# A change to a kernel

A Trainium2 kernel in raw Bass. Each change is traced through the code before it is run; then its result is given, and at the end why.

## The inputs

From the reference program:

~~~python
kernel_name = 'mk_early_fusion_d1_tok_img1024_r4_a51727'
~~~

The reference program's inputs, by name, type and shape:

~~~text
x: float32 [16, 3, 96, 96]
txt: float32 [16, 77, 256]
L0_tok_W: float32 [256, 768]
L0_tok_b: float32 [256]
L0_tok_pos_embd: float32 [1, 36, 256]
L0_attn_ln_gamma: float32 [256]
L0_attn_ln_beta: float32 [256]
L0_attn_W_in: float32 [256, 1160]
L0_attn_b_in: float32 [1160]
L0_attn_A_log: float32 [8]
L0_attn_D_skip: float32 [8]
L0_attn_dt_bias: float32 [8]
L0_attn_W_out: float32 [512, 256]
L0_attn_b_out: float32 [256]
L0_ffn_Wr: float32 [8, 256]
L0_ffn_br: float32 [8]
L0_ffn_W1: float32 [8, 1024, 256]
L0_ffn_b1: float32 [8, 1024]
L0_ffn_W2: float32 [8, 256, 1024]
L0_ffn_b2: float32 [8, 256]
L0_ffn_gamma: float32 [256]
L0_ffn_beta: float32 [256]
~~~

## The kernel

This version passes the check below. Parts that the changes do not touch are left out, as marked.

~~~python
from contextlib import ExitStack
import numpy as np
import concourse.bass as bass
from concourse import mybir
F32 = mybir.dt.float32
BF16 = mybir.dt.bfloat16
U32 = mybir.dt.uint32
ALU = mybir.AluOpType
ACT = mybir.ActivationFunctionType
AXIS_X = mybir.AxisListType.X
BATCH, IMG, TXT, DIM = 16, 36, 77, 256
LEN = IMG + TXT
TOK = BATCH * LEN
PATCH = 768
INNER, STATE, HEADS, HEAD = 512, 64, 8, 64
PROJ = 2 * INNER + 2 * STATE + HEADS
EXPERTS, HIDDEN = 8, 1024
EPS = 1e-5
P = 128
KP = PATCH // P
KD = DIM // P
KI = INNER // P
KF = HIDDEN // P
TOP = 2
TILES = (TOP * TOK + EXPERTS * (P - 1)) // P
MOST = -(-TOK // P) - 1
WSIZE = KD * HIDDEN + KF * DIM
BIAS_ROWS = EXPERTS * (HIDDEN + DIM) // P
W_FIRST = 2
HALVES = 2
HH = HIDDEN // HALVES
KH = HH // P
CHUNKS = 4
PER = BATCH // CHUNKS
HALF = BATCH * IMG // 2
HPB = 4
RING = 2
RT_PICKED = 6
DM = 17
C_Z, C_X, C_BC, C_DT = 0, INNER, 2 * INNER, 2 * INNER + 2 * STATE
def build(nc, d, out):
    with ExitStack() as ctx:
        def sem(name):
            return ctx.enter_context(nc.semaphore(name))
        top = [16512]
        def place(name, shape, dt=F32, at=None):
            size = 4
            for n in shape[1:]:
                size *= n
            size = -(-size // 32) * 32
            where = top[0] if at is None else at[0]
            t = nc.alloc_sbuf_tensor_at(name, list(shape), dt, offset=where)
            if at is None:
                top[0] += size
            else:
                at[0] += size
            return t
        ident = place("ident", [P, P])
        iota8 = place("iota8", [LEN, BATCH * EXPERTS])
        zeros = place("zeros", [P, DIM])
        rowmask = place("rowmask", [LEN, 1])
        fgam = place("fgam", [LEN, DIM])
# ... lines 63 to 67 left out
        bdt = place("bdt", [LEN, HEADS])
        exp_a = place("exp_a", [LEN, HEADS])
        wr = place("wr", [P, KD, EXPERTS])
        mhalf = place("mhalf", [LEN, BATCH])
        stats = place("stats", [LEN, BATCH * 6])
        mv = place("mv", [LEN, BATCH * 2])
        mv2 = place("mv2", [LEN, BATCH * 2])
        ve = place("ve", [LEN, BATCH])
        rstd = place("rstd", [LEN, BATCH])
        rstd2 = place("rstd2", [LEN, BATCH])
        dt_all = place("dt_all", [LEN, BATCH * HEADS])
        dec_all = place("dec_all", [LEN, BATCH * HEADS])
        logit = place("logit", [LEN, BATCH * EXPERTS])
        mx8 = place("mx8", [LEN, BATCH * 8])
        ix8 = place("ix8", [LEN, BATCH * 8], U32)
        t128 = [place(f"t128_{i}", [LEN, BATCH * HEADS]) for i in range(6)]
        t16 = [place(f"t16_{i}", [LEN, BATCH]) for i in range(6)]
        small = place("small", [LEN, MOST + TILES])
        before = place("before", [LEN, 2 * LEN])
        grid = place("grid", [LEN, TILES * EXPERTS])
        r8 = [place(f"r8_{i}", [LEN, EXPERTS]) for i in range(7)]
        tile_row = place("tile_row", [LEN, TILES])
        tile_slot = place("tile_slot", [LEN, TILES], U32)
        placef = [place(f"placef{i}", [LEN, BATCH]) for i in range(TOP)]
        place_of = [place(f"place_of{i}", [LEN, BATCH], U32) for i in range(TOP)]
# ... lines 93 to 95 left out
        hn_all = place("hn_all", [LEN, BATCH * DIM])
        h_all = place("h_all", [LEN, BATCH * DIM])
        delta = place("delta", [LEN, HPB * LEN])
        bx = place("bx", [LEN, INNER])
        bz = place("bz", [LEN, INNER])
        posb = place("posb", [IMG, DIM])
        tokb = place("tokb", [IMG, DIM])
        bout = place("bout", [LEN, DIM])
        phase = top[0]
        a = [phase]
        xs_all = place("xs_all", [LEN, BATCH * INNER], at=a)
        sz_all = place("sz_all", [LEN, BATCH * INNER], at=a)
        s_all = place("s_all", [LEN, BATCH * LEN], at=a)
        w_out = place("w_out", [P, KI, DIM], at=a)
        work = a[0]
        a = [work]
        w_in = place("w_in", [P, KD, PROJ], at=a)
        nslot = [place(f"nslot{i}", [LEN, DIM], at=a) for i in range(RING)]
        nt = [place(f"nt{i}", [P, KD, LEN], at=a) for i in range(RING)]
        bct = [place(f"bct{i}", [P, LEN], at=a) for i in range(RING)]
        ct = [place(f"ct{i}", [STATE, LEN], at=a) for i in range(RING)]
        zt = [place(f"zt{i}", [LEN, INNER], at=a) for i in range(RING)]
        work_top = a[0]
        b = [phase]
        bsrc = place("bsrc", [BIAS_ROWS, P], at=b)
        bres = [place(f"bres{i}", [BIAS_ROWS, P], at=b) for i in range(2)]
        bpart = [place(f"bpart{i}", [BIAS_ROWS, P], BF16, at=b) for i in range(3)]
        patch = place("patch", [P, KP, BATCH * IMG], at=b)
# ... lines 124 to 126 left out
        decs = [place(f"decs{i}", [LEN, HEADS], at=a) for i in range(RING)]
        dtx = [place(f"dtx{i}", [LEN, INNER], at=a) for i in range(RING)]
        xsd = [place(f"xsd{i}", [LEN, INNER], at=a) for i in range(RING)]
        gm = [place(f"gm{i}", [LEN, HEADS * LEN], at=a) for i in range(RING)]
        yb = [place(f"yb{i}", [LEN, INNER], at=a) for i in range(RING)]
        yt = [place(f"yt{i}", [P, KI, LEN], at=a) for i in range(RING)]
        tslot = [place(f"tslot{i}", [LEN, DIM], at=a) for i in range(RING)]
# ... lines 134 to 152 left out
        bank = [ctx.enter_context(nc.psum_tensor(f"bank{i}", [P, 512], F32)) for i in range(6)]
        pair = ctx.enter_context(nc.psum_tensor("pair", [P, 2, 512], F32))
        bank += [pair[:, 0, :], pair[:, 1, :]]
        xg = nc.dram_tensor("xg", [TILES * P, DIM], F32).ap()
        yg = nc.dram_tensor("yg", [TILES * P, DIM], F32).ap()
        h_dram = nc.dram_tensor("h_dram", [LEN, BATCH * DIM], F32).ap()
        u_dram = nc.dram_tensor("u_dram", [LEN, BATCH * DIM], F32).ap()
        bparts = nc.dram_tensor("bparts", [3, EXPERTS * (HIDDEN + DIM)], BF16).ap()
        settled = sem("settled")
        ld_tok, ld_h, ld_proj, ld_ssm, ld_row = (sem(n) for n in ("ld_tok", "ld_h", "ld_proj", "ld_ssm", "ld_row"))
        emb_mm, emb_sb, img_t, img_rows = (sem(n) for n in ("emb_mm", "emb_sb", "img_t", "img_rows"))
        ln, pw, res_done, bdt_done, expa_done = (sem(n) for n in ("ln", "pw", "res_done", "bdt_done", "expa_done"))
        ns_done, t_done, nt_done, bc_mm, dt_mm, xs_mm, z_mm, s_mm = (
            sem(n) for n in ("ns_done", "t_done", "nt_done", "bc_mm", "dt_mm", "xs_mm", "z_mm", "s_mm"))
        bc_ev, c_ev, dt_ev, xs_ev, z_ev, sz_done, s_ev = (
            sem(n) for n in ("bc_ev", "c_ev", "dt_ev", "xs_ev", "z_ev", "sz_done", "s_ev"))
        dm, em, dec_done, mixed = (sem(n) for n in ("dm", "em", "dec_done", "mixed"))
        decs_done, prep_done, b_mm, scan_done, g_done, y_mm, ya_done, y2_done, t4_mm, yt_done, o_mm, h1_done = (
            sem(n) for n in ("decs_done", "prep_done", "b_mm", "scan_done", "g_done", "y_mm", "ya_done", "y2_done", "t4_mm",
                             "yt_done", "o_mm", "h1_done"))
        st_done, ag_done, ve_done, pow_done, tg_done, t2_mm, tc_done, tt_done, l_mm, lg_done, mxd, mi_done = (
            sem(n) for n in ("st_done", "ag_done", "ve_done", "pow_done", "tg_done", "t2_mm", "tc_done", "tt_done",
                             "l_mm", "lg_done", "mxd", "mi_done"))
        rt, rt_exp, rt_cnt, table_done, places_done, zero_set, zero_out, placed = (
            sem(n) for n in ("rt", "rt_exp", "rt_cnt", "table_done", "places_done", "zero_set", "zero_out", "placed"))
        ld_bias, bias_step, bias_out, bias_in = (sem(n) for n in ("ld_bias", "bias_step", "bias_out", "bias_in"))
        w_ld = [sem(f"w_ld{e}") for e in range(EXPERTS)]
# ... lines 180 to 184 left out
        block = ctx.enter_context(nc.Block())
        def settle(eng):
            eng.sem_inc(settled, 1)
        def cols(b, n=DIM):
            return bass.ds(b * n, n)
        def pairs(eng, first, last, body):
            n = (last - first) // 2
            with eng.Fori(0, n) as p:
                for s in range(2):
                    body(p * 2 + (first + s), (first + s) % 2)
            for b in range(first + 2 * n, last):
                body(b, b % 2)
        def skewed(eng, stages, count=BATCH, peel=0):
            lo, hi = min(lag for lag, _ in stages), max(lag for lag, _ in stages)
            first, last = max(hi, peel), count + lo
            if (last - first) % 2:
                last -= 1
            def turn(n, parity):
                for lag, f in stages:
                    if not isinstance(n, int) or 0 <= n - lag < count:
                        f(n - lag, (parity - lag) % 2)
            for n in range(lo, first):
                turn(n, n % 2)
            with eng.Fori(0, (last - first) // 2) as p:
                for s in range(2):
                    turn(p * 2 + (first + s), (first + s) % 2)
            for n in range(last, count + hi):
                turn(n, n % 2)
        @block.sync
        def _(sp):
            sp.dma_start(patch[:, :, :], d["patch"]).then_inc(ld_tok, 16)
            sp.dma_start(w_tok[:, :, :], d["w_tok"]).then_inc(ld_tok, 16)
            sp.dma_start(ident[:, :], d["ident"]).then_inc(ld_tok, 16)
            sp.dma_start(h_all[IMG:LEN, :].rearrange("p (b c) -> p b c", b=BATCH),
                         d["txt"].rearrange("b t c -> t b c")).then_inc(ld_h, 16)
            sp.dma_start(w_in[:, :, :], d["w_in"]).then_inc(ld_proj, 16)
            sp.dma_start(b_bc[:, :], d["b_bc"]).then_inc(ld_proj, 16)
            sp.dma_start(gam_t[:, :], d["gam_t"]).then_inc(ld_proj, 16)
            sp.dma_start(bet_t[:, :], d["bet_t"]).then_inc(ld_proj, 16)
            sp.dma_start(delta[:, :], d["delta"]).then_inc(ld_ssm, 16)
            sp.dma_start(w_out[:, :, :], d["w_out"]).then_inc(ld_ssm, 16)
            sp.dma_start(wr[:, :, :], d["wr"]).then_inc(ld_ssm, 16)
            sp.dma_start(iota8[:, :], d["iota8"]).then_inc(ld_ssm, 16)
            sp.dma_start(small[:, :], d["small"].partition_broadcast(LEN)).then_inc(ld_ssm, 16)
            sp.dma_start(before[:, :], d["before"]).then_inc(ld_ssm, 16)
            sp.wait_ge(zero_set, 1)
            sp.dma_start(xg.rearrange("(a p) n -> p a n", p=P),
                         zeros[:, :].unsqueeze(1).to_broadcast([P, TILES, DIM])).then_inc(zero_out, 16)
            for i in range(3):
                sp.wait_ge(bias_step, 2 * i + 1)
                sp.dma_start(bparts[i:i + 1, :].rearrange("o (r c) -> (o r) c", c=P), bpart[i][:, :]
                             ).then_inc(bias_out, 16)
            sp.wait_ge(bias_out, 48)
            sp.dma_start(bias3[:, :, :], bparts.rearrange("i (e n) -> i e n", e=EXPERTS)).then_inc(bias_in, 16)
            def keep(b, s):
                sp.wait_ge(tc_done, b + (1 + RING))
                settle(sp)
                sp.dma_start(u_dram[:, cols(b)], hn_all[:, cols(b)]).then_inc(kept, 16)
                sp.dma_start(h_dram[:, cols(b)], h_all[:, cols(b)]).then_inc(kept, 16)
            pairs(sp, 0, BATCH, keep)
            sp.sem_inc(x_in, 16)
            sp.sem_inc(y_out, 16 * RING)
            sp.wait_ge(placed, 16 * TOP * BATCH)
            sp.wait_ge(kept, 32 * BATCH)
            def load_rows(i, s):
                sp.wait_ge(xc_mm, i + 1)
                sp.wait_ge(x_in, i * 16 + 16)
                settle(sp)
                sp.dma_start(xrow[s][:, :], xg[bass.ds(i * P, P), :]).then_inc(x_in, 16)
            def store_rows(i, s):
                sp.wait_ge(yr_ev, i + 2)
                sp.wait_ge(y_out, i * 16 + 16 * RING)
                settle(sp)
                sp.dma_start(yg[bass.ds(i * P, P), :], yrow[s][:, :]).then_inc(y_out, 16)
            skewed(sp, [(-2, load_rows), (1, store_rows)], TILES)
            dst = out.rearrange("b t c -> t b c")
            for c in range(CHUNKS):
                sp.wait_ge(fin, (c + 1))
                sp.dma_start(dst[:, 4 * c:4 * c + 4, :],
                             h_end[:, c * 4 * DIM:(c + 1) * 4 * DIM].rearrange("p (b c) -> p b c", b=4)
                             ).then_inc(out_done, 16)
            sp.wait_ge(out_done, 16 * CHUNKS)
        @block.tensor
        def _(pe):
# ... lines 269 to 284 left out
            for s in (t_done, s_mm):
                pe.sem_inc(s, RING)
            pe.wait_ge(img_rows, BATCH // 2)
            pe.wait_ge(ld_proj, 64)
            def turn_rows(b, s):
                pe.wait_ge(ns_done, b + 1)
                pe.wait_ge(nt_done, b + 1)
                for k in range(KD):
                    mm = pe.transpose(bank[s][:, k * P:k * P + LEN], nslot[s][:, k * P:(k + 1) * P],
                                      ident[0:LEN, 0:LEN])
                mm.then_inc(t_done, 1)
            def project(b, s, ahead=True):
                pe.wait_ge(nt_done, b + 1 + RING)
                pe.wait_ge(bc_ev, b + 1)
                for k in range(KD):
                    mm = pe.matmul(bank[2][:, 0:LEN], w_in[:, k, C_BC:C_DT], nt[s][:, k, :],
                                   start=(k == 0), stop=(k == KD - 1))
                mm.then_inc(bc_mm, 1)
                pe.wait_ge(s_ev, b + 1)
                for k in range(KD):
                    mm = pe.matmul(bank[3][0:LEN, 256:256 + HEADS], nt[s][:, k, :], w_in[:, k, C_DT:PROJ],
                                   start=(k == 0), stop=(k == KD - 1))
                mm.then_inc(dt_mm, 1)
                pe.wait_ge(xs_ev, b + 1)
                for k in range(KD):
                    mm = pe.matmul(bank[4][0:LEN, :], nt[s][:, k, :], w_in[:, k, C_X:C_BC],
                                   start=(k == 0), stop=(k == KD - 1))
                mm.then_inc(xs_mm, 1)
                if ahead:
                    turn_rows(b + 1, 1 - s)
                pe.wait_ge(z_ev, b + 1)
                for k in range(KD):
                    mm = pe.matmul(bank[5][0:LEN, :], nt[s][:, k, :], w_in[:, k, C_Z:C_X],
                                   start=(k == 0), stop=(k == KD - 1))
                mm.then_inc(z_mm, 1)
                pe.wait_ge(c_ev, b + 1)
                pe.wait_ge(dt_ev, b + 1)
                pe.matmul(bank[3][0:LEN, 0:LEN], bct[s][0:STATE, :], ct[s][:, :],
                          start=True, stop=True).then_inc(s_mm, 1)
            turn_rows(0, 0)
            pairs(pe, 0, BATCH - 2, project)
            project(BATCH - 2, 0)
            project(BATCH - 1, 1, ahead=False)
            pe.wait_ge(ld_ssm, 96)
            for s in (b_mm, y_mm, t4_mm, t2_mm, o_mm, l_mm):
                pe.sem_inc(s, RING)
            pe.wait_ge(s_ev, BATCH + 1)
            pe.wait_ge(dt_ev, BATCH)
            pe.wait_ge(xs_ev, BATCH + 1)
            pe.wait_ge(z_ev, BATCH + 1)
            pe.wait_ge(bc_ev, BATCH + 1)
            def spread_decays(b, s):
                pe.wait_ge(decs_done, b + 1)
                pe.wait_ge(scan_done, b + 1)
                for h in range(HEADS):
                    mm = pe.transpose(pair[0:LEN, h // HPB, h % HPB * LEN:(h % HPB + 1) * LEN],
                                      decs[s][:, h:h + 1].to_broadcast([LEN, LEN]), ident[0:LEN, 0:LEN])
                mm.then_inc(b_mm, 1)
            def turn_target(b, s):
                pe.wait_ge(tg_done, b + 1)
                pe.wait_ge(tt_done, b + 1)
                for k in range(KD):
                    mm = pe.transpose(bank[3][:, k * P:k * P + LEN], tslot[s][:, k * P:(k + 1) * P],
                                      ident[0:LEN, 0:LEN])
                mm.then_inc(t2_mm, 1)
            def mix(b, s):
                pe.wait_ge(g_done, b + 1)
                pe.wait_ge(prep_done, b + 1)
                pe.wait_ge(ya_done, b + 2)
                for h in range(HEADS):
                    mm = pe.matmul(bank[0][0:LEN, h * HEAD:(h + 1) * HEAD], gm[s][:, h * LEN:(h + 1) * LEN],
                                   dtx[s][:, h * HEAD:(h + 1) * HEAD], start=True, stop=True)
                mm.then_inc(y_mm, 1)
            def project_out(b, s):
                pe.wait_ge(yt_done, b + 1 + 1)
                pe.wait_ge(h1_done, b + 1)
                for k in range(KI):
                    mm = pe.matmul(bank[2][0:LEN, 0:DIM], yt[s][:, k, :], w_out[:, k, :],
                                   start=(k == 0), stop=(k == KI - 1))
                mm.then_inc(o_mm, 1)
            def logits(b, s):
                pe.wait_ge(tt_done, b + 1 + 1)
                pe.wait_ge(lg_done, b + 1)
                for k in range(KD):
                    mm = pe.matmul(bank[4][0:LEN, 0:EXPERTS], tt[s][:, k, :], wr[:, k, :],
                                   start=(k == 0), stop=(k == KD - 1))
                mm.then_inc(l_mm, 1)
            def turn_gated(b, s):
                pe.wait_ge(y2_done, b + 1)
                pe.wait_ge(yt_done, b + 1)
                for k in range(KI):
                    mm = pe.transpose(bank[1][:, k * P:k * P + LEN], yb[s][:, k * P:(k + 1) * P],
                                      ident[0:LEN, 0:LEN])
                mm.then_inc(t4_mm, 1)
# ... lines 379 to 391 left out
            def turn_x(i, s):
                pe.wait_ge(x_in, i * 16 + 32)
                pe.wait_ge(xc_ev, i + 1)
                for k in range(KD):
                    mm = pe.transpose(bank[0][:, k * P:(k + 1) * P], xrow[s][:, k * P:(k + 1) * P], ident[:, :])
                mm.then_inc(xc_mm, 1)
            expert_of = [None, None]
            def look_up(product):
                def stage(i, s):
                    expert_of[product] = pe.value_load(tile_slot[0:1, bass.ds(i, 1)], min_val=0, max_val=EXPERTS - 1)
                return stage
# ... lines 403 to 419 left out
            def turn_hidden(half):
                def stage(i, s):
                    pe.wait_ge(h_ev, i * HALVES + (half + 1 + HALVES))
                    pe.wait_ge(hc_ev, i * HALVES + (half + 1))
                    for k in range(KH):
                        at = (half * KH + k) * P
                        mm = pe.transpose(bank[3 + half][:, k * P:(k + 1) * P], hrow[s][:, at:at + P], ident[:, :])
                    mm.then_inc(hc_mm, 1)
                return stage
# ... lines 429 to 443 left out
        def _(act):
            act.dma_start(posb[:, :], d["pos"]).then_inc(ld_h, 16)
            act.dma_start(tokb[:, :], d["tok_b"].partition_broadcast(IMG)).then_inc(ld_h, 16)
            act.dma_start(bout[:, :], d["b_out"].partition_broadcast(LEN)).then_inc(ld_row, 16)
            act.dma_start(rows8[:, :], d["rows8"].partition_broadcast(LEN)).then_inc(ld_row, 16)
            act.dma_start(bx[:, :], d["b_x"].partition_broadcast(LEN)).then_inc(ld_row, 16)
            act.dma_start(bz[:, :], d["b_z"].partition_broadcast(LEN)).then_inc(ld_row, 16)
            act.dma_start(rowmask[:, :], d["rowmask"]).then_inc(ld_row, 16)
            act.dma_start(fgam[:, :], d["f_gam"].partition_broadcast(LEN)).then_inc(ld_row, 16)
# ... lines 453 to 459 left out
            act.wait_ge(ld_row, 112)
            act.activation(exp_a[:, :], rows8[:, 2 * HEADS:3 * HEADS], ACT.Exp).then_inc(expa_done, 1)
            act.sem_inc(nt_done, RING)
            for s in (bc_ev, s_ev):
                act.sem_inc(s, 1)
            act.wait_ge(ld_proj, 64)
            def norm_t(b, s):
                act.wait_ge(t_done, b + 1 + RING)
                act.wait_ge(s_mm, b + 1)
                for k in range(KD):
                    i = act.activation(nt[s][:, k, :], bank[s][:, k * P:k * P + LEN], ACT.Identity,
                                       bias=bet_t[:, k:k + 1], scale=gam_t[:, k:k + 1])
                i.then_inc(nt_done, 1)
            def evacuate(b, s, ahead=True):
                act.wait_ge(bc_mm, b + 1)
                act.wait_ge(s_mm, b + 1)
                act.activation(bct[s][:, :], bank[2][:, 0:LEN], ACT.Identity, bias=b_bc[:, 0:1]).then_inc(bc_ev, 1)
                act.wait_ge(bc_ev, b + 1 + 1)
                act.activation(ct[s][:, :], bct[s][STATE:P, :], ACT.Copy).then_inc(c_ev, 1)
                if ahead:
                    norm_t(b + 1, 1 - s)
                act.wait_ge(s_mm, b + 1 + RING)
                settle(act)
                act.activation(s_all[:, bass.ds(b * LEN, LEN)], bank[3][0:LEN, 0:LEN], ACT.Copy).then_inc(s_ev, 1)
                act.wait_ge(z_ev, b + 1 + 1)
                settle(act)
                act.activation(sz_all[:, cols(b, INNER)], zt[s][:, :], ACT.Silu).then_inc(sz_done, 1)
            act.sem_inc(sz_done, RING)
            norm_t(0, 0)
            pairs(act, 0, BATCH - 2, evacuate)
            evacuate(BATCH - 2, 0)
            evacuate(BATCH - 1, 1, ahead=False)
            act.wait_ge(dm, 2)
            act.activation(t128[2][:, :], t128[0][:, :], ACT.Exp).then_inc(em, 1)
            act.wait_ge(dm, DM)
            act.activation(dec_all[:, :], t128[3][:, :], ACT.Exp, bias=rowmask[:, 0:1], scale=-1.0).then_inc(dec_done, 1)
            for s in (tt_done, yt_done):
                act.sem_inc(s, 1)
            act.sem_inc(tc_done, RING)
            def keep_target(b, s):
                act.wait_ge(tg_done, b + 1)
                settle(act)
                act.activation(hn_all[:, cols(b)], tslot[s][:, :], ACT.Copy).then_inc(tc_done, 1)
                act.wait_ge(t2_mm, b + 1 + RING)
                act.wait_ge(l_mm, b + 1)
                act.activation(tt[s][:, :, :], bank[3][:, 0:KD * P].rearrange("p (k c) -> p k c", k=KD)[:, :, 0:LEN],
                               ACT.Copy).then_inc(tt_done, 1)
            def gated_t(b, s):
                act.wait_ge(t4_mm, b + 1 + RING)
                act.wait_ge(o_mm, b + 1)
                act.activation(yt[s][:, :, :], bank[1][:, :].rearrange("p (k c) -> p k c", k=KI)[:, :, 0:LEN],
                               ACT.Copy).then_inc(yt_done, 1)
            def slot_decays(b, s):
                act.wait_ge(b_mm, b + 1)
                settle(act)
                act.activation(decs[s][:, :], dec_all[:, cols(b, HEADS)], ACT.Copy).then_inc(decs_done, 1)
            act.wait_ge(dec_done, 1)
            act.wait_ge(s_mm, BATCH + RING)
            act.wait_ge(sz_done, BATCH + RING)
            act.wait_ge(z_ev, BATCH + 1)
            skewed(act, [(2, gated_t), (-1, slot_decays), (4, keep_target)])
            act.wait_ge(rt, 1)
            act.activation(t16[1][:, :], t16[0][:, :], ACT.Exp).then_inc(rt_exp, 1)
            def load_expert(e):
                act.dma_start(w_all[:, EXPERTS - 1 - e, :], d["experts"][e]).then_inc(w_ld[e], 16)
            act.wait_ge(mixed, 1)
            for e in range(W_FIRST):
                load_expert(e)
            def load_next(i, s):
                if isinstance(i, int) and i + W_FIRST < EXPERTS:
                    load_expert(i + W_FIRST)
            act.sem_inc(h_ev, HALVES)
            def relu(half):
                def stage(i, s):
                    act.wait_ge(h_mm, i * HALVES + (half + 1 + HALVES * RING))
                    act.wait_ge(hc_mm, i * HALVES + HALVES)
                    act.activation(hrow[s][:, half * HH:(half + 1) * HH], bank[1 + half][:, :],
                                   ACT.Relu).then_inc(h_ev, 1)
                return stage
            skewed(act, [(0, relu(0)), (0, relu(1)), (0, load_next)], TILES, peel=EXPERTS - W_FIRST)
            shift = t16[0]
            for b in range(BATCH):
# ... lines 542 to 544 left out
                act.activation(u_end[:, at], u_end[:, at], ACT.Identity, bias=shift[:, b:b + 1],
                               scale=rstd[:, b:b + 1]).then_inc(tail_norm, 1)
        @block.vector
        def _(dve):
            dve.memset(mhalf[:, :], -0.5).then_inc(ln, 1)
            dve.memset(zeros[:, :], 0.0).then_inc(zero_set, 1)
            dve.memset(ones3[:, :], 1.0)
            dve.wait_ge(ld_h, 48)
            dve.tensor_tensor(posb[:, :], posb[:, :], tokb[:, :], ALU.add).then_inc(ln, 1)
            dve.wait_ge(ln, 2)
            for g in range(BATCH // 2):
                dve.wait_ge(img_t, g + 1)
                dve.tensor_tensor(h_all[0:IMG, 2 * g * DIM:(2 * g + 2) * DIM].rearrange("p (b c) -> p b c", b=2),
                                  bank[4 + g % 4][0:IMG, :].rearrange("p (b c) -> p b c", b=2),
                                  posb[:, :].unsqueeze(1).to_broadcast([IMG, 2, DIM]),
                                  ALU.add).then_inc(img_rows, 1)
            dve.wait_ge(img_rows, BATCH // 2)
            def mean_var(rows, out_mv, base):
                with dve.Fori(0, BATCH) as b:
                    dve.bn_stats(stats[:, bass.ds(b * 6, 6)], rows[:, cols(b)]).then_inc(ln, 1)
                dve.wait_ge(ln, base + BATCH)
                for b in range(BATCH):
                    dve.bn_aggr(out_mv[:, 2 * b:2 * b + 2], stats[:, 6 * b:6 * b + 6]).then_inc(ln, 1)
                dve.wait_ge(ln, base + 2 * BATCH)
                dve.tensor_scalar(ve[:, :], out_mv[:, 1:2 * BATCH:2], EPS, None, ALU.add).then_inc(ln, 1)
                return base + 2 * BATCH + 1
            dve.wait_ge(ld_bias, 16)
            for i, rest in enumerate((bsrc, *bres)):
                dve.tensor_copy(bpart[i][:, :], rest[:, :]).then_inc(bias_step, 1)
                if i < 2:
                    dve.wait_ge(bias_step, 2 * i + 1)
                    dve.tensor_tensor(bres[i][:, :], rest[:, :], bpart[i][:, :], ALU.subtract).then_inc(bias_step, 1)
                    dve.wait_ge(bias_step, 2 * i + 2)
            n = mean_var(h_all, mv, 2)
            dve.wait_ge(pw, 1)
            with dve.Fori(0, BATCH) as b:
                dve.tensor_scalar(hn_all[:, cols(b)], h_all[:, cols(b)], mv[:, bass.ds(b * 2, 1)],
                                  rstd[:, bass.ds(b, 1)], ALU.subtract, ALU.mult).then_inc(ln, 1)
            n += BATCH
            dve.wait_ge(ln, n)
            n = mean_var(hn_all, mv2, n)
            dve.wait_ge(ld_row, 112)
            dve.tensor_tensor(bdt[:, :], rows8[:, 0:HEADS], rows8[:, HEADS:2 * HEADS], ALU.add).then_inc(bdt_done, 1)
            dve.wait_ge(bdt_done, 1)
            dve.wait_ge(pw, 2)
            dve.wait_ge(bias_out, 48)
            for s in (xs_ev, z_ev):
                dve.sem_inc(s, 1)
            def norm_rows(b, s):
                dve.wait_ge(t_done, b + 1)
                dve.tensor_scalar(nslot[s][:, :], hn_all[:, cols(b)], mv2[:, bass.ds(b * 2, 1)],
                                  rstd2[:, bass.ds(b, 1)], ALU.subtract, ALU.mult).then_inc(ns_done, 1)
            def add_biases(b, s, ahead=True):
                if ahead:
                    norm_rows(b + 1, 1 - s)
                dve.wait_ge(dt_mm, b + 1)
                dve.tensor_tensor(dt_all[:, cols(b, HEADS)], bank[3][0:LEN, 256:256 + HEADS], bdt[:, :],
                                  ALU.add).then_inc(dt_ev, 1)
                dve.wait_ge(xs_mm, b + 1)
                dve.tensor_tensor(xs_all[:, cols(b, INNER)], bank[4][0:LEN, :], bx[:, :], ALU.add).then_inc(xs_ev, 1)
                dve.wait_ge(z_mm, b + 1)
                dve.wait_ge(sz_done, b + 1)
                dve.tensor_tensor(zt[s][:, :], bank[5][0:LEN, :], bz[:, :], ALU.add).then_inc(z_ev, 1)
            norm_rows(0, 0)
            pairs(dve, 0, BATCH - 2, add_biases)
            add_biases(BATCH - 2, 0)
            add_biases(BATCH - 1, 1, ahead=False)
            count = [0]
            def step(i):
                count[0] += 1
                i.then_inc(dm, 1)
                dve.wait_ge(dm, count[0])
            x, neg, e_, q, q2 = dt_all, t128[0], t128[2], t128[4], t128[5]
            dve.wait_ge(dt_ev, BATCH)
            step(dve.tensor_scalar(t128[1][:, :], x[:, :], 0.0, None, ALU.max))
            step(dve.scalar_tensor_tensor(neg[:, :], x[:, :], -1.0, x[:, :], ALU.mult, ALU.min))
            dve.wait_ge(em, 1)
            step(dve.tensor_scalar(t128[3][:, :], e_[:, :], 2.0, None, ALU.add))
            step(dve.reciprocal(neg[:, :], t128[3][:, :]))
            step(dve.tensor_tensor(q[:, :], e_[:, :], neg[:, :], ALU.mult))
            step(dve.tensor_tensor(q2[:, :], q[:, :], q[:, :], ALU.mult))
            step(dve.tensor_scalar(t128[3][:, :], q2[:, :], 1.0 / 17, None, ALU.mult))
# ... lines 627 to 629 left out
            step(dve.scalar_tensor_tensor(dt_all[:, :], t128[3][:, :], 2.0, t128[1][:, :], ALU.mult, ALU.add))
            dve.wait_ge(expa_done, 1)
            step(dve.tensor_tensor(t128[3][:, :].rearrange("p (b h) -> p b h", h=HEADS),
                                   dt_all[:, :].rearrange("p (b h) -> p b h", h=HEADS),
# ... lines 634 to 648 left out
            def add_skip(b, s):
                dve.wait_ge(y_mm, b + 1 + RING)
                dve.wait_ge(prep_done, b + 1)
                dve.wait_ge(t4_mm, b + 1)
                dve.tensor_tensor(yb[s][:, :], bank[0][0:LEN, :], xsd[s][:, :], ALU.add).then_inc(ya_done, 1)
            def weigh(b, s):
                dve.wait_ge(scan_done, b + 1 + 1)
                g3 = gm[s][:, :].rearrange("p (h t) -> p h t", h=HEADS)
                dve.tensor_tensor(g3, g3, s_all[:, bass.ds(b * LEN, LEN)].unsqueeze(1).to_broadcast([LEN, HEADS, LEN]),
                                  ALU.mult).then_inc(g_done, 1)
            def add_residual(b, s):
                dve.wait_ge(o_mm, b + 1 + RING)
# ... lines 661 to 663 left out
                settle(dve)
                dve.bn_stats(est[s][:, :], h_all[:, cols(b)]).then_inc(st_done, 1)
                dve.wait_ge(st_done, b + 1)
                settle(dve)
                dve.bn_aggr(emv[s][:, :], est[s][:, :]).then_inc(ag_done, 1)
                dve.wait_ge(ag_done, b + 1)
                dve.tensor_scalar(eve[s][:, :], emv[s][:, 1:2], EPS, None, ALU.add).then_inc(ve_done, 1)
            def add_router_bias(b, s):
                dve.wait_ge(l_mm, b + 1 + RING)
                at = cols(b, EXPERTS)
                dve.tensor_tensor(logit[:, at], bank[4][0:LEN, 0:EXPERTS], rows8[:, 4 * HEADS:5 * HEADS],
                                  ALU.add).then_inc(lg_done, 1)
            def norm_target(b, s):
                dve.wait_ge(pow_done, b + 1)
                dve.wait_ge(t2_mm, b + 1)
                dve.wait_ge(tc_done, b + 1)
                dve.tensor_scalar(tslot[s][:, :], h_all[:, cols(b)], emv[s][:, 0:1], ers[s][:, :],
                                  ALU.subtract, ALU.mult).then_inc(tg_done, 1)
            skewed(dve, [(5, add_router_bias), (3, add_residual), (0, scan), (1, add_skip), (3, norm_target),
                         (0, weigh)])
# ... lines 684 to 693 left out
            def step(i, *also):
                picked[0] += 1
                i.then_inc(rt, 1)
                dve.wait_ge(rt, picked[0])
            def by_batch(t):
                return t[:, :].rearrange("p (b e) -> p b e", e=EXPERTS)
            def per_expert(t):
                return t[:, :].unsqueeze(2).to_broadcast([LEN, BATCH, EXPERTS])
# ... lines 702 to 716 left out
            def by_expert(t):
                return t[:, :].rearrange("p (e b) -> p e b", e=EXPERTS)
# ... lines 719 to 751 left out
            def columns_x(i, s):
                dve.wait_ge(xc_mm, i + (1 + RING))
                dve.wait_ge(h_mm, i * HALVES + HALVES)
                dve.tensor_copy(xcol[s][:, :, :], bank[0][:, 0:DIM].rearrange("p (k c) -> p k c", k=KD)
                                ).then_inc(xc_ev, 1)
            def columns_hidden(half):
                def stage(i, s):
                    dve.wait_ge(hc_mm, i * HALVES + (half + 1 + HALVES * RING))
                    dve.wait_ge(yr_mm, i + 1)
                    dve.tensor_copy(hcol[s][:, half * KH:(half + 1) * KH, :],
                                    bank[3 + half][:, :].rearrange("p (k c) -> p k c", k=KH)).then_inc(hc_ev, 1)
                return stage
            def results(i, s):
                dve.wait_ge(yr_mm, i + (1 + RING))
                dve.wait_ge(y_out, i * 16 + 16)
                dve.tensor_copy(yrow[s][:, :], bank[5][:, 0:DIM]).then_inc(yr_ev, 1)
# ... lines 768 to 771 left out
            def tail_step(i):
                at_tail[0] += 1
                i.then_inc(tail, 1)
            for c in range(CHUNKS):
# ... lines 776 to 792 left out
                at = slice(c * PER, (c + 1) * PER)
                dve.scalar_tensor_tensor(shift[:, at], mv[:, 2 * c * PER:2 * (c + 1) * PER:2], -1.0, rstd[:, at],
                                         ALU.mult, ALU.mult).then_inc(tail_shift, 1)
                dve.wait_ge(tail_norm, (c + 1) * PER)
                at = slice(c * PER * DIM, (c + 1) * PER * DIM)
                x4 = u_end[:, at].rearrange("p (b c) -> p b c", b=PER)
                tail_step(dve.tensor_tensor(x4, x4, fgam[:, :].unsqueeze(1).to_broadcast([LEN, PER, DIM]), ALU.mult))
                dve.wait_ge(tail, at_tail[0])
                dve.tensor_tensor(h_end[:, at], h_end[:, at], u_end[:, at], ALU.add).then_inc(fin, 1)
        @block.gpsimd
        def _(pool):
            def power(i, dst, value):
                pool.wait_ge(ln, value)
                pool.tensor_tensor(dst[:, :], ve[:, :], mhalf[:, :], ALU.pow).then_inc(pw, 1)
            one = 2 * BATCH + 1
            power(1, rstd, 2 + one)
            pool.wait_ge(ln, 2 + one + BATCH)
            pool.wait_ge(ld_row, 112)
            pool.tensor_tensor(h_all[:, :], h_all[:, :], hn_all[:, :], ALU.add).then_inc(res_done, 1)
            power(2, rstd2, 2 + one + BATCH + one)
            pool.wait_ge(res_done, 1)
            h3 = h_all[:, :].rearrange("p (b c) -> p b c", b=BATCH)
            pool.tensor_tensor(h3, h3, bout[:, :].unsqueeze(1).to_broadcast([LEN, BATCH, DIM]),
                               ALU.add).then_inc(res_done, 1)
            pool.wait_ge(dec_done, 1)
            pool.wait_ge(s_mm, BATCH + RING)
            pool.wait_ge(sz_done, BATCH + RING)
            pool.wait_ge(xs_ev, BATCH + 1)
            def by_head(t):
                return t.rearrange("p (h c) -> p h c", h=HEADS)
            def prepare(b, s):
                pool.wait_ge(y_mm, b + 1)
                pool.wait_ge(ya_done, b + 1)
                x = by_head(xs_all[:, cols(b, INNER)])
                pool.tensor_tensor(by_head(dtx[s][:, :]), x,
                                   dt_all[:, cols(b, HEADS)].unsqueeze(2).to_broadcast([LEN, HEADS, HEAD]), ALU.mult)
                pool.tensor_tensor(by_head(xsd[s][:, :]), x,
                                   rows8[:, 3 * HEADS:4 * HEADS].unsqueeze(2).to_broadcast([LEN, HEADS, HEAD]),
                                   ALU.mult).then_inc(prep_done, 1)
            def gate(b, s):
                pool.wait_ge(ya_done, b + 1 + RING)
                pool.tensor_tensor(yb[s][:, :], yb[s][:, :], sz_all[:, cols(b, INNER)], ALU.mult).then_inc(y2_done, 1)
            def inverse_root(b, s):
                pool.wait_ge(ve_done, b + 1)
                pool.tensor_tensor(ers[s][:, :], eve[s][:, :], mhalf[:, 0:1], ALU.pow).then_inc(pow_done, 1)
            skewed(pool, [(0, prepare), (3, inverse_root), (1, gate)])
            pool.wait_ge(l_mm, BATCH + RING)
            pool.wait_ge(mi_done, BATCH)
# ... lines 841 to 844 left out
            pool.drain().then_inc(mixed, 1)
            pool.wait_ge(zero_out, 16)
            pool.wait_ge(places_done, 1)
            for b in range(BATCH):
                for dst in place_of:
                    pool.indirect_dma_start(xg[:, :], bass.IndirectOffsetOnAxis(dst[:, b:b + 1], 0),
                                            hn_all[:, b * DIM:(b + 1) * DIM], None).then_inc(placed, 16)
            pool.wait_ge(yr_mm, 2 * (MOST + 1) + RING)
            pool.wait_ge(kept, 32 * BATCH)
# ... lines 854 to 857 left out
            pool.tensor_tensor(h3, h3, fbet[:, :].unsqueeze(1).to_broadcast([LEN, BATCH, DIM]),
                               ALU.add).then_inc(hb_done, 1)
            pool.wait_ge(y_out, 16 * (TILES + RING))
            for c in range(CHUNKS + 1):
                if c < CHUNKS:
# ... lines 863 to 867 left out
                if c > 0:
                    at = slice((c - 1) * PER, c * PER)
                    pool.wait_ge(tail_ve, c)
                    pool.tensor_tensor(rstd[:, at], ve[:, at], mhalf[:, at], ALU.pow).then_inc(tail_pow, 1)
def kernel(x, txt, L0_tok_W, L0_tok_b, L0_tok_pos_embd, L0_attn_ln_gamma, L0_attn_ln_beta, L0_attn_W_in,
           L0_attn_b_in, L0_attn_A_log, L0_attn_D_skip, L0_attn_dt_bias, L0_attn_W_out, L0_attn_b_out, L0_ffn_Wr,
# ... lines 874 to 876 left out
    def tiles(w, k):
        return np.asarray(w).reshape(k, P, -1).transpose(1, 0, 2)
# ... lines 879 to 885 left out
    arrays = {
# ... lines 887 to 907 left out
        "delta": np.tile(eye[:LEN, :LEN], (1, HPB)),
        "iota8": np.tile(np.arange(EXPERTS, dtype=np.float32), (LEN, BATCH)),
# ... lines 910 to 915 left out
    d = {k[3:]: nc.dram_tensor(k, v.shape, F32, kind="ExternalInput").ap() for k, v in arrays.items()}
    out = nc.dram_tensor("out", (BATCH, LEN, DIM), F32, kind="ExternalOutput").ap()
# ... lines 918 to 921 left out
~~~

## The check

Each version is built for the chip and then run in the instruction-level simulator with its race detector on. The run must end, and the outputs must be finite and agree with the reference within bounds. A version can fail by a data race, a semaphore race, a deadlock, NaN or inf, wrong values, a read of memory that it has not written, or a refusal by the build. The simulator fills memory that was never written with NaN and refuses most reads of bytes that still belong to an earlier tile.

## Change 1, to the kernel above

~~~diff
--- before.py
+++ after.py
@@ -71,10 +71,8 @@
         mhalf = place("mhalf", [LEN, BATCH])
         stats = place("stats", [LEN, BATCH * 6])
         mv = place("mv", [LEN, BATCH * 2])
-        mv2 = place("mv2", [LEN, BATCH * 2])
         ve = place("ve", [LEN, BATCH])
         rstd = place("rstd", [LEN, BATCH])
-        rstd2 = place("rstd2", [LEN, BATCH])
         dt_all = place("dt_all", [LEN, BATCH * HEADS])
         dec_all = place("dec_all", [LEN, BATCH * HEADS])
         logit = place("logit", [LEN, BATCH * EXPERTS])
@@ -114,7 +112,8 @@
         nt = [place(f"nt{i}", [P, KD, LEN], at=a) for i in range(RING)]
         bct = [place(f"bct{i}", [P, LEN], at=a) for i in range(RING)]
         ct = [place(f"ct{i}", [STATE, LEN], at=a) for i in range(RING)]
-        zt = [place(f"zt{i}", [LEN, INNER], at=a) for i in range(RING)]
+        nst, nmv, nve, nrs = ([[place(f"{name}{j}_{i}", [LEN, n], at=a) for i in range(RING)] for j in range(2)]
+                              for name, n in (("nst", 6), ("nmv", 2), ("nve", 1), ("nrs", 1)))
         work_top = a[0]
         b = [phase]
         bsrc = place("bsrc", [BIAS_ROWS, P], at=b)
@@ -161,7 +160,10 @@
         settled = sem("settled")
         ld_tok, ld_h, ld_proj, ld_ssm, ld_row = (sem(n) for n in ("ld_tok", "ld_h", "ld_proj", "ld_ssm", "ld_row"))
         emb_mm, emb_sb, img_t, img_rows = (sem(n) for n in ("emb_mm", "emb_sb", "img_t", "img_rows"))
-        ln, pw, res_done, bdt_done, expa_done = (sem(n) for n in ("ln", "pw", "res_done", "bdt_done", "expa_done"))
+        ln, n1_done, res_sum, res_done, bdt_done, expa_done = (
+            sem(n) for n in ("ln", "n1_done", "res_sum", "res_done", "bdt_done", "expa_done"))
+        nst_done, nag_done, nve_done, npow_done = ([sem(f"{name}{j}") for j in range(2)] for name in
+                                                   ("nst_done", "nag_done", "nve_done", "npow_done"))
         ns_done, t_done, nt_done, bc_mm, dt_mm, xs_mm, z_mm, s_mm = (
             sem(n) for n in ("ns_done", "t_done", "nt_done", "bc_mm", "dt_mm", "xs_mm", "z_mm", "s_mm"))
         bc_ev, c_ev, dt_ev, xs_ev, z_ev, sz_done, s_ev = (
@@ -227,15 +229,15 @@
             sp.dma_start(iota8[:, :], d["iota8"]).then_inc(ld_ssm, 16)
             sp.dma_start(small[:, :], d["small"].partition_broadcast(LEN)).then_inc(ld_ssm, 16)
             sp.dma_start(before[:, :], d["before"]).then_inc(ld_ssm, 16)
-            sp.wait_ge(zero_set, 1)
-            sp.dma_start(xg.rearrange("(a p) n -> p a n", p=P),
-                         zeros[:, :].unsqueeze(1).to_broadcast([P, TILES, DIM])).then_inc(zero_out, 16)
             for i in range(3):
                 sp.wait_ge(bias_step, 2 * i + 1)
                 sp.dma_start(bparts[i:i + 1, :].rearrange("o (r c) -> (o r) c", c=P), bpart[i][:, :]
                              ).then_inc(bias_out, 16)
             sp.wait_ge(bias_out, 48)
             sp.dma_start(bias3[:, :, :], bparts.rearrange("i (e n) -> i e n", e=EXPERTS)).then_inc(bias_in, 16)
+            sp.wait_ge(zero_set, 1)
+            sp.dma_start(xg.rearrange("(a p) n -> p a n", p=P),
+                         zeros[:, :].unsqueeze(1).to_broadcast([P, TILES, DIM])).then_inc(zero_out, 16)
             def keep(b, s):
                 sp.wait_ge(tc_done, b + (1 + RING))
                 settle(sp)
@@ -293,7 +295,7 @@
                     mm = pe.transpose(bank[s][:, k * P:k * P + LEN], nslot[s][:, k * P:(k + 1) * P],
                                       ident[0:LEN, 0:LEN])
                 mm.then_inc(t_done, 1)
-            def project(b, s, ahead=True):
+            def project_narrow(b, s):
                 pe.wait_ge(nt_done, b + 1 + RING)
                 pe.wait_ge(bc_ev, b + 1)
                 for k in range(KD):
@@ -310,8 +312,7 @@
                     mm = pe.matmul(bank[4][0:LEN, :], nt[s][:, k, :], w_in[:, k, C_X:C_BC],
                                    start=(k == 0), stop=(k == KD - 1))
                 mm.then_inc(xs_mm, 1)
-                if ahead:
-                    turn_rows(b + 1, 1 - s)
+            def project_z(b, s):
                 pe.wait_ge(z_ev, b + 1)
                 for k in range(KD):
                     mm = pe.matmul(bank[5][0:LEN, :], nt[s][:, k, :], w_in[:, k, C_Z:C_X],
@@ -321,10 +322,7 @@
                 pe.wait_ge(dt_ev, b + 1)
                 pe.matmul(bank[3][0:LEN, 0:LEN], bct[s][0:STATE, :], ct[s][:, :],
                           start=True, stop=True).then_inc(s_mm, 1)
-            turn_rows(0, 0)
-            pairs(pe, 0, BATCH - 2, project)
-            project(BATCH - 2, 0)
-            project(BATCH - 1, 1, ahead=False)
+            skewed(pe, [(0, project_narrow), (-1, turn_rows), (0, project_z)])
             pe.wait_ge(ld_ssm, 96)
             for s in (b_mm, y_mm, t4_mm, t2_mm, o_mm, l_mm):
                 pe.sem_inc(s, RING)
@@ -470,27 +468,24 @@
                     i = act.activation(nt[s][:, k, :], bank[s][:, k * P:k * P + LEN], ACT.Identity,
                                        bias=bet_t[:, k:k + 1], scale=gam_t[:, k:k + 1])
                 i.then_inc(nt_done, 1)
-            def evacuate(b, s, ahead=True):
+            def keep_bc(b, s):
                 act.wait_ge(bc_mm, b + 1)
                 act.wait_ge(s_mm, b + 1)
                 act.activation(bct[s][:, :], bank[2][:, 0:LEN], ACT.Identity, bias=b_bc[:, 0:1]).then_inc(bc_ev, 1)
                 act.wait_ge(bc_ev, b + 1 + 1)
                 act.activation(ct[s][:, :], bct[s][STATE:P, :], ACT.Copy).then_inc(c_ev, 1)
-                if ahead:
-                    norm_t(b + 1, 1 - s)
+            def keep_scores(b, s):
                 act.wait_ge(s_mm, b + 1 + RING)
                 settle(act)
                 act.activation(s_all[:, bass.ds(b * LEN, LEN)], bank[3][0:LEN, 0:LEN], ACT.Copy).then_inc(s_ev, 1)
-                act.wait_ge(z_ev, b + 1 + 1)
-                settle(act)
-                act.activation(sz_all[:, cols(b, INNER)], zt[s][:, :], ACT.Silu).then_inc(sz_done, 1)
-            act.sem_inc(sz_done, RING)
-            norm_t(0, 0)
-            pairs(act, 0, BATCH - 2, evacuate)
-            evacuate(BATCH - 2, 0)
-            evacuate(BATCH - 1, 1, ahead=False)
+            skewed(act, [(0, keep_bc), (-1, norm_t), (0, keep_scores)])
             act.wait_ge(dm, 2)
             act.activation(t128[2][:, :], t128[0][:, :], ACT.Exp).then_inc(em, 1)
+            act.wait_ge(z_ev, BATCH + 1)
+            def gate_value(b, s):
+                z = sz_all[:, cols(b, INNER)]
+                act.activation(z, z, ACT.Silu).then_inc(sz_done, 1)
+            pairs(act, 0, BATCH, gate_value)
             act.wait_ge(dm, DM)
             act.activation(dec_all[:, :], t128[3][:, :], ACT.Exp, bias=rowmask[:, 0:1], scale=-1.0).then_inc(dec_done, 1)
             for s in (tt_done, yt_done):
@@ -515,8 +510,6 @@
                 act.activation(decs[s][:, :], dec_all[:, cols(b, HEADS)], ACT.Copy).then_inc(decs_done, 1)
             act.wait_ge(dec_done, 1)
             act.wait_ge(s_mm, BATCH + RING)
-            act.wait_ge(sz_done, BATCH + RING)
-            act.wait_ge(z_ev, BATCH + 1)
             skewed(act, [(2, gated_t), (-1, slot_decays), (4, keep_target)])
             act.wait_ge(rt, 1)
             act.activation(t16[1][:, :], t16[0][:, :], ACT.Exp).then_inc(rt_exp, 1)
@@ -559,15 +552,6 @@
                                   posb[:, :].unsqueeze(1).to_broadcast([IMG, 2, DIM]),
                                   ALU.add).then_inc(img_rows, 1)
             dve.wait_ge(img_rows, BATCH // 2)
-            def mean_var(rows, out_mv, base):
-                with dve.Fori(0, BATCH) as b:
-                    dve.bn_stats(stats[:, bass.ds(b * 6, 6)], rows[:, cols(b)]).then_inc(ln, 1)
-                dve.wait_ge(ln, base + BATCH)
-                for b in range(BATCH):
-                    dve.bn_aggr(out_mv[:, 2 * b:2 * b + 2], stats[:, 6 * b:6 * b + 6]).then_inc(ln, 1)
-                dve.wait_ge(ln, base + 2 * BATCH)
-                dve.tensor_scalar(ve[:, :], out_mv[:, 1:2 * BATCH:2], EPS, None, ALU.add).then_inc(ln, 1)
-                return base + 2 * BATCH + 1
             dve.wait_ge(ld_bias, 16)
             for i, rest in enumerate((bsrc, *bres)):
                 dve.tensor_copy(bpart[i][:, :], rest[:, :]).then_inc(bias_step, 1)
@@ -575,40 +559,46 @@
                     dve.wait_ge(bias_step, 2 * i + 1)
                     dve.tensor_tensor(bres[i][:, :], rest[:, :], bpart[i][:, :], ALU.subtract).then_inc(bias_step, 1)
                     dve.wait_ge(bias_step, 2 * i + 2)
-            n = mean_var(h_all, mv, 2)
-            dve.wait_ge(pw, 1)
-            with dve.Fori(0, BATCH) as b:
-                dve.tensor_scalar(hn_all[:, cols(b)], h_all[:, cols(b)], mv[:, bass.ds(b * 2, 1)],
-                                  rstd[:, bass.ds(b, 1)], ALU.subtract, ALU.mult).then_inc(ln, 1)
-            n += BATCH
-            dve.wait_ge(ln, n)
-            n = mean_var(hn_all, mv2, n)
             dve.wait_ge(ld_row, 112)
             dve.tensor_tensor(bdt[:, :], rows8[:, 0:HEADS], rows8[:, HEADS:2 * HEADS], ALU.add).then_inc(bdt_done, 1)
             dve.wait_ge(bdt_done, 1)
-            dve.wait_ge(pw, 2)
-            dve.wait_ge(bias_out, 48)
             for s in (xs_ev, z_ev):
                 dve.sem_inc(s, 1)
-            def norm_rows(b, s):
+            def moments(j, rows, b, s):
+                settle(dve)
+                dve.bn_stats(nst[j][s][:, :], rows[:, cols(b)]).then_inc(nst_done[j], 1)
+                dve.wait_ge(nst_done[j], b + 1)
+                settle(dve)
+                dve.bn_aggr(nmv[j][s][:, :], nst[j][s][:, :]).then_inc(nag_done[j], 1)
+                dve.wait_ge(nag_done[j], b + 1)
+                dve.tensor_scalar(nve[j][s][:, :], nmv[j][s][:, 1:2], EPS, None, ALU.add).then_inc(nve_done[j], 1)
+            def first_moments(b, s):
+                moments(0, h_all, b, s)
+            def first_norm(b, s):
+                dve.wait_ge(npow_done[0], b + 1)
+                dve.tensor_scalar(hn_all[:, cols(b)], h_all[:, cols(b)], nmv[0][s][:, 0:1], nrs[0][s][:, :],
+                                  ALU.subtract, ALU.mult).then_inc(n1_done, 1)
+                dve.wait_ge(n1_done, b + 1)
+                moments(1, hn_all, b, s)
+            def second_norm(b, s):
+                dve.wait_ge(npow_done[1], b + 1)
                 dve.wait_ge(t_done, b + 1)
-                dve.tensor_scalar(nslot[s][:, :], hn_all[:, cols(b)], mv2[:, bass.ds(b * 2, 1)],
-                                  rstd2[:, bass.ds(b, 1)], ALU.subtract, ALU.mult).then_inc(ns_done, 1)
-            def add_biases(b, s, ahead=True):
-                if ahead:
-                    norm_rows(b + 1, 1 - s)
+                dve.tensor_scalar(nslot[s][:, :], hn_all[:, cols(b)], nmv[1][s][:, 0:1], nrs[1][s][:, :],
+                                  ALU.subtract, ALU.mult).then_inc(ns_done, 1)
+            def add_dt_bias(b, s):
                 dve.wait_ge(dt_mm, b + 1)
                 dve.tensor_tensor(dt_all[:, cols(b, HEADS)], bank[3][0:LEN, 256:256 + HEADS], bdt[:, :],
                                   ALU.add).then_inc(dt_ev, 1)
+            def add_x_bias(b, s):
+                if isinstance(b, int) and b == 0:
+                    dve.wait_ge(bias_out, 48)
                 dve.wait_ge(xs_mm, b + 1)
                 dve.tensor_tensor(xs_all[:, cols(b, INNER)], bank[4][0:LEN, :], bx[:, :], ALU.add).then_inc(xs_ev, 1)
+            def add_z_bias(b, s):
                 dve.wait_ge(z_mm, b + 1)
-                dve.wait_ge(sz_done, b + 1)
-                dve.tensor_tensor(zt[s][:, :], bank[5][0:LEN, :], bz[:, :], ALU.add).then_inc(z_ev, 1)
-            norm_rows(0, 0)
-            pairs(dve, 0, BATCH - 2, add_biases)
-            add_biases(BATCH - 2, 0)
-            add_biases(BATCH - 1, 1, ahead=False)
+                dve.tensor_tensor(sz_all[:, cols(b, INNER)], bank[5][0:LEN, :], bz[:, :], ALU.add).then_inc(z_ev, 1)
+            skewed(dve, [(-2, second_norm), (0, add_dt_bias), (-4, first_moments), (0, add_x_bias),
+                         (-3, first_norm), (0, add_z_bias)], peel=1)
             count = [0]
             def step(i):
                 count[0] += 1
@@ -801,22 +791,25 @@
                 dve.tensor_tensor(h_end[:, at], h_end[:, at], u_end[:, at], ALU.add).then_inc(fin, 1)
         @block.gpsimd
         def _(pool):
-            def power(i, dst, value):
-                pool.wait_ge(ln, value)
-                pool.tensor_tensor(dst[:, :], ve[:, :], mhalf[:, :], ALU.pow).then_inc(pw, 1)
-            one = 2 * BATCH + 1
-            power(1, rstd, 2 + one)
-            pool.wait_ge(ln, 2 + one + BATCH)
+            pool.wait_ge(ln, 1)
             pool.wait_ge(ld_row, 112)
-            pool.tensor_tensor(h_all[:, :], h_all[:, :], hn_all[:, :], ALU.add).then_inc(res_done, 1)
-            power(2, rstd2, 2 + one + BATCH + one)
-            pool.wait_ge(res_done, 1)
-            h3 = h_all[:, :].rearrange("p (b c) -> p b c", b=BATCH)
-            pool.tensor_tensor(h3, h3, bout[:, :].unsqueeze(1).to_broadcast([LEN, BATCH, DIM]),
-                               ALU.add).then_inc(res_done, 1)
+            def first_root(b, s):
+                pool.wait_ge(nve_done[0], b + 1)
+                pool.tensor_tensor(nrs[0][s][:, :], nve[0][s][:, :], mhalf[:, 0:1], ALU.pow).then_inc(npow_done[0], 1)
+            def second_root(b, s):
+                pool.wait_ge(nve_done[1], b + 1)
+                pool.tensor_tensor(nrs[1][s][:, :], nve[1][s][:, :], mhalf[:, 0:1], ALU.pow).then_inc(npow_done[1], 1)
+            def residual(b, s):
+                h = h_all[:, cols(b)]
+                pool.wait_ge(n1_done, b + 1)
+                settle(pool)
+                pool.tensor_tensor(h, h, hn_all[:, cols(b)], ALU.add).then_inc(res_sum, 1)
+                pool.wait_ge(res_sum, b + 1)
+                settle(pool)
+                pool.tensor_tensor(h, h, bout[:, :], ALU.add).then_inc(res_done, 1)
+            skewed(pool, [(-4, first_root), (-3, second_root), (-3, residual)])
             pool.wait_ge(dec_done, 1)
             pool.wait_ge(s_mm, BATCH + RING)
-            pool.wait_ge(sz_done, BATCH + RING)
             pool.wait_ge(xs_ev, BATCH + 1)
             def by_head(t):
                 return t.rearrange("p (h c) -> p h c", h=HEADS)
@@ -831,6 +824,8 @@
                                    ALU.mult).then_inc(prep_done, 1)
             def gate(b, s):
                 pool.wait_ge(ya_done, b + 1 + RING)
+                pool.wait_ge(sz_done, b + 1)
+                settle(pool)
                 pool.tensor_tensor(yb[s][:, :], yb[s][:, :], sz_all[:, cols(b, INNER)], ALU.mult).then_inc(y2_done, 1)
             def inverse_root(b, s):
                 pool.wait_ge(ve_done, b + 1)
~~~

### Trace

**Step 1. The hunks in order.**
- Placement: `mv2` and `rstd2` go.
- Work region: `zt` goes. `nst`, `nmv`, `nve`, `nrs` arrive, two norms by two slots each.
- Semaphores: `pw` goes. `n1_done`, `res_sum` and four pairs arrive.
- SP: the zero fill of `xg` moves behind the bias DMAs.
- PE: `project` splits into `project_narrow` and `project_z` under `skewed`.
- ACT: `evacuate` splits. Silu becomes `gate_value`, in place on `sz_all` after all z rows. `sz_done` loses its head start of 2, and two ACT waits go.
- DVE: `mean_var` goes. Both norms run per batch in six skewed stages, the `bias_out` wait moves to `add_x_bias(0)`, and z goes straight to `sz_all`.
- Pool: per-batch roots and residual replace whole-tile work. The `sz_done` wait moves into `gate`.

**Step 2. Do the loops cover every batch?**
- DVE: lo=-4, hi=0, peel=1 give first=1 and last=12. The difference is odd, so last=11. Turns -4..0 are peeled, 1..10 looped, 11..15 peeled. Turn 10 runs `first_moments(14)`, turn 11 batch 15.
- Pool: lo=-4, hi=-3, first=0, last=12. Turns -4..-1 are peeled, 0..11 looped. `range(12, 13)` gives turn 12 with `second_root(15)` and `residual(15)`.
- PE and ACT: lo=-1, so last goes from 15 to 14. Turn -1 does `turn_rows(0)` or `norm_t(0)`.

Slots use `(parity - lag) % 2`, which equals b % 2 each time. Coverage is complete.

**Step 3. Can the four engines block each other?**
At DVE turn -4, `first_moments(0)` raises `nve_done[0]` to 1, and Pool turn -4 roots it. Turn -3 does `first_moments(1)`, then `first_norm(0)` with `npow_done[0]` at 1. Pool turn -3 gives `second_root(0)`. Turn -2 starts with `second_norm(0)`: `npow_done[1]` 1 comes from Pool turn -3, and `t_done` ≥ 1 is met by the initial 2.

In middle turn 5, `second_norm(7)` needs `npow_done[1]` 8 from Pool turn 4, and `t_done` 8, which means `turn_rows(5)`. That sits in PE turn 4 behind `project_narrow(4)`, whose `xs_ev` 5 and `s_ev` 5 come from batch 3. `add_dt_bias(5)` needs PE past `project_z(4)`, which wants `z_ev` 5 (batch 3) and `dt_ev` 5 (batch 4, DVE turn 4). `add_z_bias(5)` needs `turn_rows(6)`, fed by `second_norm(6)` in DVE turn 4.

In turn 15 only the bias stages remain, and PE skips `turn_rows(16)`. Each need points to an earlier place, so no cycle forms.

**Step 4. Are the two-slot statistics reused safely?**
Slot 0 of `nmv[0]` is read by `first_norm(b)` and rewritten by `first_moments(b+2)` one turn later. `dve.wait_ge(n1_done, b + 1)` stands between.

For `nve[0]`, Pool's read for b is finished once DVE passes `npow_done[0]` ≥ b+1 in `first_norm(b)`, again before the rewrite. `nrs[0]` is rewritten by Pool only after `nve_done[0]` ≥ b+3, which DVE raises after that same `n1_done` wait.

For norm 1, `second_norm(b)` is in turn b-2 and `moments(1, ..., b+2)` in turn b-1. No wait on `ns_done` by DVE stands between. Could `bn_aggr` overwrite `nmv[1]` during the read? Both are DVE instructions. The Trainium skill's TensorE page calls ACT and DVE strict FIFO, and its VectorE page's warning concerns read-after-write. This is write-after-read, with `bn_stats` and its `nst_done` wait between. The same order covers Pool's rewrite of `nrs[1]`: it waits for `nve_done[1]` ≥ b+3, raised behind `second_norm(b)` in the DVE queue.

Reads after writes are waited: `nst_done`, then `nag_done`, then `nve_done` and `npow_done`.

**Step 5. Does the residual spoil `h_all`?**
`residual(b)` writes `h_all` columns b after `n1_done` ≥ b+1. Both readers, `first_moments(b)` and `first_norm(b)`, are finished then. Pool and DVE only read `hn_all` columns b together. Pool's second add waits for `res_sum` ≥ b+1, so its cores are ordered. Later, `keep_target` overwrites `hn_all` only after `pow_done`, behind every residual on Pool. `mhalf` is covered by `ln` ≥ 1, whose first increment is its memset. `bout` is covered by `ld_row` 112.

`res_done` now ends at 16 instead of 2. Its consumer is unseen, and add_residual is partly left out. Even a threshold of 2 would be met, and `o_mm` follows `y2_done`, from a Pool gate behind all the residuals.

**Step 6. Does the later `bias_out` wait expose the bias buffers?**
`bpart` starts 512 + 1024 = 1536 bytes into the phase and ends at 3072, inside `xs_all` batches 0 and 1 (2048 bytes each). The first writer is `add_x_bias(0)`, which is peeled, so `isinstance(b, int)` holds and the wait to 48 is emitted. `sz_all` starts at 32768. SP's bias stores need `bias_step` 1, 3, 5, and DVE issues those before the skew. PE's `patch` reads precede `img_rows`. Closed for the printed buffers; lines 124 to 126 are left out.

**Step 7. Work-region overlap.**
In bytes: `w_in` 9280, `nslot` 2048, `nt` 1856, `bct` 960, `ct` 960 reach 15104; the statistics end at 15616. In the next phase, if `decs` starts at `work`, `dtx` and `xsd` end at 8256, `gm` at 15488, and `yb[0]` follows. So `gm[1]` and `yb[0]` lie over the statistics. DVE writes both first, and it has passed every `npow_done` wait. `dtx` and `xsd` lie over `w_in`, whose last readers are behind `pool.wait_ge(s_mm, BATCH + RING)`. The removed `sz_done` waits protected `zt`, which no longer exists. The use of `work_top` is left out.

**Step 8. Silu in place.**
`z_ev` starts at 1 and reaches 17; ACT waits for `BATCH + 1` before any `gate_value`. Before that ACT sends `em`, so DVE's steps do not depend on the Silu pass. `sz_done` reaches 16, and `gate(15)` wants 16. Printed waits of `BATCH + RING` on it are all removed. PE's reuse of bank 5 waits for `z_ev`, raised by DVE's read. All batches are covered, each read and written once.

**Step 9. The rest.**
`xg` zeroing still precedes the scatters through `zero_out` 16, and `zeros` is not rewritten in printed code. `pow` on `[LEN, 1]` is the form `inverse_root` already uses, with all operands in SBUF. `mv`, `rstd` and `ve` are still placed for the tail. The arithmetic keeps its order: h + hn, then bout.

**Step 10. Forecast.**
No fault follows from the printed lines. The riskiest new access is the rewrite of `nmv[1][s]` and `nrs[1][s]` behind `second_norm`, closed by DVE's `nst_done` wait and `pool.wait_ge(nve_done[1], b + 1)`. Some doubt stays with left-out lines that may name `pw`, `sz_done` or `work_top`. The version is expected to pass.

Verdict before the run: it passes the check (chance of passing: 83 in 100).

### Result

The version passed the check.

## Why change 1 passed

A near version failed with a data race:

~~~text
RaceCondition: Single-core race (core 0)
WRITE(xs_all_110) without proper synchronization with prior op READ(bpart0_142) that updates bias_out to 16, but this WRITE only waited on bias_out >= 0. The prior op is SDMA packets on HWDGE queue of SP (qSPDynamicHW) engines 0,1,2,3,4,5,6,7,8,9,10,11,12,13,14,15 (#14 on engine 0).
Prior Instruction I-205 :  SP DMACopy wait:S[bias_step]>=1 out=[dt.bfloat16@bparts_set:[[128, 80], [1, 128]]] in=[dt.bfloat16@bpart0_142_set:[[128, 80], [1, 128]]] queue=qSPDynamicHW mode=Copy oob_is_err=True cce_op=AluOpType.bypass single_packet=False ant_dge_precooked=True  update:S[bias_out]+=16
[cut]
~~~

From that version to this one:

~~~diff
--- before.py
+++ after.py
@@ -599,5 +599,5 @@
                 dve.tensor_tensor(sz_all[:, cols(b, INNER)], bank[5][0:LEN, :], bz[:, :], ALU.add).then_inc(z_ev, 1)
             skewed(dve, [(-2, second_norm), (0, add_dt_bias), (-4, first_moments), (0, add_x_bias),
-                         (-3, first_norm), (0, add_z_bias)])
+                         (-3, first_norm), (0, add_z_bias)], peel=1)
             count = [0]
             def step(i):
~~~

The place most easily broken is the moved `dve.wait_ge(bias_out, 48)`. By the code's placement, the three `bpart` buffers occupy bytes 1536 to 3072 of the phase region, inside batches 0 and 1 of `xs_all` (2048 bytes each). SP's DMAs read them, so DVE may not write `xs_all` before those DMAs complete. The rule comes from the code's Python: the wait is emitted only under `if isinstance(b, int) and b == 0:`.

With `peel=1`, `skewed` has `first` = 1, so turn 0 is unrolled. `add_x_bias` receives the integer 0 and the wait stands before its first write. The FIFO order of DVE's queue covers the later batches.

Without it, `first` = max(0, 0) = 0 and `last` = 12. Turn 0 falls inside `eng.Fori`, where b is a loop expression. The unrolled turns -4 to -1 skip `add_x_bias`, and turns 12 to 15 pass nonzero integers, so no wait is ever built. The message agrees: WRITE(xs_all_110) against READ(bpart0_142) by SP's I-205, with the write having "only waited on bias_out >= 0". The kernel before the change had an unconditional `dve.wait_ge(bias_out, 48)` ahead of the loops.

The trace in hindsight. The forecast was right. Step 6 decided it: the byte overlap, the peeled `add_x_bias(0)` and the integer test, which the near run confirms. Step 2 had the turn counts (first=1, last=11). Step 10 ranked the rewrite of `nmv[1][s]` and `nrs[1][s]` as riskiest, while the near run failed at step 6's place.

Step 7 rested on guesses: that `decs` starts at `work`, and that DVE writes `gm` first, which lies in the left-out part of `scan`. Step 5 left the consumer of `res_done` open, and step 6 lines 124 to 126. The pass settles that nothing unseen still needs `pw` or the old `sz_done` counts, and that the simulator found no race there. It settles nothing about the chip.

To carry over. When a one-time wait is moved into a loop stage behind a Python test such as `isinstance(b, int) and b == 0`, compute the unrolled range and confirm that this trip gets an integer. Then check which buffers the first write overlays.
